# A change to a kernel

A Trainium2 kernel in raw Bass for eight cores. Each change is traced through the code before it is run; then its result is given, and at the end why.

## The inputs

From the reference program:

~~~python
kernel_name = 'mk_conv_seq_d4_conv_nchw16_3e5210'
~~~

The reference program's inputs, by name, type and shape, before any split over the cores:

~~~text
x: float32 [8, 16, 512, 512]
L0_conv_w1: float32 [16, 16, 3, 3]
L0_conv_b1: float32 [16]
L0_conv_w2: float32 [16, 16, 3, 3]
L0_conv_b2: float32 [16]
L1_conv_w1: float32 [16, 16, 3, 3]
L1_conv_b1: float32 [16]
L1_conv_w2: float32 [16, 16, 3, 3]
L1_conv_b2: float32 [16]
L2_conv_w1: float32 [16, 16, 3, 3]
L2_conv_b1: float32 [16]
L2_conv_w2: float32 [16, 16, 3, 3]
L2_conv_b2: float32 [16]
L3_conv_W1: float32 [1, 32]
L3_conv_b1: float32 [32]
L3_conv_W2: float32 [32, 16]
L3_conv_b2: float32 [16]
L3_conv_c: float32 []
L3_conv_L_multiplier: float32 []
L3_conv_init_L: float32 []
~~~

## The kernel

This version passes the check below.

~~~python
from contextlib import ExitStack
import numpy as np
import concourse.bass as bass
from concourse import mybir
ALU = mybir.AluOpType
ACT = mybir.ActivationFunctionType
F32 = mybir.dt.float32
CORES = 8
P = 128
IMAGES, CH, ROWS, COLS = 8, 16, 512, 512
Q = 32
HALF = 64
STEPS = 32
CONVS = 6
HIDDEN = 32
EPS = 1e-6
WIDTH = COLS + 2
PLANE = COLS // 2
TILES = 4
SHARED = (0,)
TURNED = (0, 0, 1, 1, 0, 0, 1)
NEAR = (3, 3, 3, 2, 2, 3)
FAR = (5, 3, 4, 2, 5, 3)
SUMS = 3
PAIR_SUMS = 2
ODD, EVEN = (PLANE + 1, 1, PLANE + 2), (0, PLANE + 1, 1)
LAG = 3.0
X_LAG = 1.3
def order():
    done, ended, jobs, now = [0] * CONVS, {}, [], 0.0
    while len(jobs) < CONVS * STEPS:
        best = None
        for c in range(CONVS):
            k, L = done[c], c + 1
            if k == STEPS or (c and done[c - 1] <= min(k + 1, STEPS - 1)):
                continue
            if L < CONVS and (k >= done[L] + NEAR[L] or k >= done[L] + FAR[L]):
                continue
            if L < CONVS and L % 2 == 0 and k >= done[L + 1] + FAR[L]:
                continue
            if c == 0 and k >= done[1] + FAR[0]:
                continue
            ready = ended[c - 1, min(k + 1, STEPS - 1)] + LAG if c else X_LAG * k
            if best is None or (max(ready, now), -c) < best[:2]:
                best = (max(ready, now), -c, c, k)
        start, _, c, k = best
        now = start + (0.83 if c in SHARED else 1.0) + (0.33 if c == CONVS - 1 else 0.0)
        ended[c, k] = now
        done[c] += 1
        jobs.append((c, k))
    return jobs
JOBS = order()
SHARED_TURNS = {job: n for n, job in enumerate(job for job in JOBS if job[0] in SHARED)}
WARMING = 4
REACH = 256 + 4 * (STEPS - 1) + 2
TABLE = REACH + COLS
SMALL = (("conv_bias", CONVS), ("w1", 1), ("b1", 1), ("out_bias", 1), ("scalars", 3))
LARGE = (("row_index", TILES * STEPS), ("w2", Q), ("distance", TABLE))
def parity(L, f):
    return (f + TURNED[L]) % 2
def seam(c, k, h, f):
    L, t = c + 1, parity(c + 1, f)
    if (h, f // 2) == (0, 0):
        first = 4 * k + 2 * t - 6 + L
        return first == -1 if L % 2 else first in (-2, 0)
    return L == CONVS and (h, f // 2, k, t) == (1, 1, STEPS - 1, 1)
def conv_kernel(nc, x, weights, small, large, out):
    with ExitStack() as ctx:
        def sb(name, shape, dt=F32):
            return ctx.enter_context(nc.sbuf_tensor(name, shape, dt))
        def sem(name):
            return ctx.enter_context(nc.semaphore(name))
        w_sb = [sb(f"w{c}", [P, 5 if c in SHARED else 3, 2, 2, Q]) for c in range(CONVS)]
        small_sb = sb("small_sb", [P, sum(n for _, n in SMALL)])
        large_sb = sb("large_sb", [P, sum(n for _, n in LARGE)])
        parts = {}
        for held, names in ((small_sb, SMALL), (large_sb, LARGE)):
            at = 0
            for name, n in names:
                parts[name] = held[:, at:at + n]
                at += n
        bias_sb, w1, b1, out_bias, scalars = (parts[n] for n, _ in SMALL)
        row_sb, w2, dist_sb = (parts[n] for n, _ in LARGE)
        nears = [sb(f"near{L}", [P, NEAR[L], 2, WIDTH]) for L in range(CONVS)]
        fars = [sb(f"far{L}", [P, FAR[L], 2, WIDTH]) for L in range(CONVS)]
        near_sums = {L: sb(f"near_sums{L}", [P, PAIR_SUMS, 2, PLANE]) for L in SHARED}
        far_sums = {L: sb(f"far_sums{L}", [P, PAIR_SUMS, 2, PLANE]) for L in SHARED}
        shared_sb = sb("shared_sb", [P, 2, 2, PLANE])
        hidden = sb("hidden", [P, TILES, COLS])
        magnitude = sb("magnitude", [P, 4])
        final_bias = sb("final_bias", [P, 1])
        kept = [None] + [nc.dram_tensor(f"kept{L}", (2, Q, 2, WIDTH), F32, kind="Internal").ap() for L in range(1, CONVS)]
        ps = ctx.enter_context(nc.psum_tensor("ps", [P, 8, COLS], F32))
        small_in, large_in = sem("small_in"), sem("large_in")
        weights_in = [sem(f"weights_in{c}") for c in range(CONVS)]
        x_near_in = [sem(f"x_near_in{i}") for i in range(NEAR[0])]
        x_far_in = [sem(f"x_far_in{i}") for i in range(FAR[0])]
        zeros_made, padded = sem("zeros_made"), sem("padded")
        prep_v, prep_a = sem("prep_v"), sem("prep_a")
        final_bias_made = sem("final_bias_made")
        hidden_made, hidden_read = sem("hidden_made"), sem("hidden_read")
        conv_done = [sem(f"conv_done{c}") for c in range(CONVS)]
        near_made = [None] + [sem(f"near_made{L}") for L in range(1, CONVS + 1)]
        far_made = [None] + [sem(f"far_made{L}") for L in range(1, CONVS)]
        next_made = [None] + [sem(f"next_made{L}") for L in range(1, CONVS)]
        last_in = [None] + [sem(f"last_in{L}") for L in range(1, CONVS)]
        weights_made = {c: sem(f"weights_made{c}") for c in SHARED}
        near_sums_made = {c: sem(f"near_sums_made{c}") for c in SHARED}
        far_sums_made = {c: sem(f"far_sums_made{c}") for c in SHARED}
        shared_done, shared_read = sem("shared_done"), sem("shared_read")
        added = {c: sem(f"added{c}") for c in SHARED}
        kept_in = [None] + [sem(f"kept_in{L}") for L in range(1, CONVS)]
        out_stored = [sem(f"out_stored{i}") for i in range(FAR[4])]
        block = ctx.enter_context(nc.Block())
        def half(h):
            return slice(HALF * h, HALF * (h + 1))
        def quad(q):
            return slice(Q * q, Q * (q + 1))
        def near(L, k):
            return nears[L][:, k % NEAR[L], :, :]
        def far(L, k):
            return fars[L][:, k % FAR[L], :, :]
        def sums(j):
            at = 2 * (j % SUMS)
            return ps[:, at:at + 2, :]
        shared = ps[:, 2 * SUMS:2 * SUMS + 2, 0:PLANE]
        @block.sync
        def _(sp):
            def load_near(k):
                sp.dma_start(near(0, k)[:, :, 1:COLS + 1], x[k, 0]).then_inc(x_near_in[k % NEAR[0]], 16)
            def load_far(k):
                sp.dma_start(far(0, k)[:, :, 1:COLS + 1], x[k, 1]).then_inc(x_far_in[k % FAR[0]], 16)
            def keep(L):
                src, dst = near(L, 0), kept[L]
                low, high = quad(TURNED[L]), quad(2 + TURNED[L])
                sp.wait_ge(near_made[L], 1)
                if L % 2 == 0:
                    for i, (q, other) in enumerate(((low, high), (high, low))):
                        sp.dma_start(dst[i, :, 0, :], src[q, 1, :]).then_inc(kept_in[L], 16)
                        sp.dma_start(dst[i, :, 1, :], src[other, 0, :]).then_inc(kept_in[L], 16)
                else:
                    sp.dma_start(dst[0], src[high, :, :]).then_inc(kept_in[L], 16)
                    sp.dma_start(dst[1, :, 0, :], src[low, 1, :]).then_inc(kept_in[L], 16)
                    sp.dma_start(dst[1, :, 1, :], src[low, 0, :]).then_inc(kept_in[L], 16)
            def complete_last(L):
                sp.wait_ge(kept_in[L], 48 if L % 2 else 64)
                sp.wait_ge(far_made[L], STEPS)
                for i, q in enumerate((quad(TURNED[L]), quad(2 + TURNED[L]))):
                    sp.dma_start(far(L, STEPS - 1)[q, :, :], kept[L][i]).then_inc(last_in[L], 16)
            def load_weights(c):
                sp.dma_start(w_sb[c][:, 0:3, :, :, :], weights[:, c]).then_inc(weights_in[c], 16)
            load_near(0)
            load_far(0)
            load_near(1)
            load_far(1)
            load_near(2)
            load_far(2)
            load_weights(1)
            load_far(3)
            sp.wait_ge(padded, 1)
            for c, k in JOBS:
                L = c + 1
                if c == 0 and k + NEAR[0] < STEPS:
                    sp.wait_ge(conv_done[0], k + 1)
                    if 0 in SHARED:
                        sp.wait_ge(near_sums_made[0], k + 1)
                    load_near(k + NEAR[0])
                if c == 0 and k == 0:
                    load_far(4)
                elif c == 0 and k < 3:
                    load_weights(k + 1)
                elif c == 1 and k == 1:
                    sp.dma_start(large_sb[:, :], large).then_inc(large_in, 16)
                elif c == 1 and 2 <= k < 4:
                    load_weights(k + 2)
                if L < CONVS and k == 0:
                    keep(L)
                if L < CONVS and k == STEPS - 1:
                    complete_last(L)
                if c == 1 and k + FAR[0] < STEPS:
                    sp.wait_ge(conv_done[0], k + 1)
                    sp.wait_ge(near_made[2], k + 1)
                    if 0 in SHARED:
                        sp.wait_ge(far_sums_made[0], k + 1)
                    load_far(k + FAR[0])
                if L == CONVS:
                    sp.wait_ge(near_made[L], k + 1)
                    sp.dma_start(out[k], far(4, k)[:, :, 1:COLS + 1]).then_inc(out_stored[k % FAR[4]], 16)
            for i in range(FAR[4]):
                sp.wait_ge(out_stored[i], 16 * ((STEPS - 1 - i) // FAR[4] + 1))
        @block.tensor
        def _(pe):
            def position(k, to):
                pe.wait_ge(hidden_made, k + 1)
                for f in range(TILES):
                    for h in range(2):
                        mm = pe.matmul(to[quad(f), h, :], w2[half(h), :], hidden[half(h), f, :],
                                       start=True, stop=False)
                mm.then_inc(hidden_read, 1)
            def wait_near(c, k):
                if c == 0:
                    pe.wait_ge(x_near_in[k % NEAR[0]], 16 * (k // NEAR[0] + 1))
                else:
                    pe.wait_ge(near_made[c], k + 1)
            def wait_far(c, k):
                if c == 0:
                    pe.wait_ge(x_far_in[k % FAR[0]], 16 * (k // FAR[0] + 1))
                elif k == STEPS - 1:
                    pe.wait_ge(last_in[c], 32)
                else:
                    pe.wait_ge(next_made[c], k + 1)
            def wait_banks(j, c, k):
                if j >= SUMS:
                    before, at = JOBS[j - SUMS]
                    if before in SHARED:
                        pe.wait_ge(added[before], at + 1)
                    else:
                        pe.wait_ge(near_made[before + 1], at + 1)
                        if before % 2 == 0:
                            pe.wait_ge(far_made[before + 1], at + 1)
                if c in SHARED and SHARED_TURNS[c, k] > 0:
                    pe.wait_ge(shared_read, SHARED_TURNS[c, k])
            def columns(c):
                if c not in SHARED:
                    return [(i, ODD[i], 0) for i in range(3)] + [(i, EVEN[i], PLANE) for i in range(3)]
                return [None, (4, ODD[0], 0), (2, ODD[2], 0), (0, EVEN[0], PLANE), (3, EVEN[2], PLANE)]
            def conv(j, c, k):
                to, L = sums(j), c + 1
                if k == 0:
                    pe.wait_ge(weights_in[c], 16)
                    if c in SHARED:
                        pe.wait_ge(weights_made[c], 1)
                wait_banks(j, c, k)
                if L == CONVS:
                    position(k, to)
                steps = columns(c)
                for n, step in enumerate(steps):
                    for t in range(2):
                        if n == 0:
                            (wait_far if t else wait_near)(c, k)
                        if step is None:
                            pe.wait_ge(far_sums_made[c] if t else near_sums_made[c], k + 1)
                            src, first = (far_sums if t else near_sums)[c][:, k % PAIR_SUMS, :, :], 0
                            at, i, start, stop = None, 1, True, True
                        else:
                            i, first, at = step
                            src = far(c, k) if t else near(c, k)
                            start = L < CONVS and (n == 0 or steps[n - 1] is None or steps[n - 1][2] != at)
                            stop = n == len(steps) - 1 or L < CONVS and steps[n + 1][2] != at
                        for f in range(TILES):
                            if parity(L, f) != t:
                                continue
                            for h in range(2):
                                end = 1 if seam(c, k, h, f) else 0
                                tile = shared[quad(f), h, :] if at is None else to[quad(f), h, at:at + PLANE]
                                mm = pe.matmul(tile, w_sb[c][half(h), i, t, end, :],
                                               src[half(h), f // 2, first:first + PLANE], start=start, stop=stop)
                    if step is None:
                        mm.then_inc(shared_done, 1)
                mm.then_inc(conv_done[c], 1)
            pe.wait_ge(zeros_made, 1)
            for _ in range(WARMING):
                for f in range(TILES):
                    for h in range(2):
                        pe.matmul(ps[quad(f), 6 + h, :], hidden[half(h), 0, 0:Q], hidden[half(h), 0, :], start=True, stop=True)
            pe.wait_ge(padded, 1)
            for j, (c, k) in enumerate(JOBS):
                conv(j, c, k)
        @block.gpsimd
        def _(pool):
            def hand_on(L, k):
                pool.wait_ge(far_made[L], k + 1)
                pool.wait_ge(near_made[L], k + 2)
                src = near(L, k + 1)
                for q in (quad(TURNED[L]), quad(2 + TURNED[L])):
                    made = nc.gpsimd.tensor_copy(out=far(L, k)[q, :, 1:COLS + 1], in_=src[q, :, 1:COLS + 1])
                made.then_inc(next_made[L], 1)
            for L in range(CONVS):
                nc.gpsimd.memset(nears[L][:, :, :, 0:WIDTH:WIDTH - 1], 0.0)
                last = nc.gpsimd.memset(fars[L][:, :, :, 0:WIDTH:WIDTH - 1], 0.0)
            last.then_inc(padded, 1)
            pool.wait_ge(padded, 1)
            for c, k in JOBS:
                if c < CONVS - 1 and k > 0:
                    hand_on(c + 1, k - 1)
        @block.scalar
        def _(act):
            def prepare():
                act.wait_ge(prep_v, 5)
                nc.scalar.activation(dist_sb, dist_sb, ACT.Ln, bias=1.0).then_inc(prep_a, 1)
                nc.scalar.activation(row_sb, row_sb, ACT.Ln, bias=1.0).then_inc(prep_a, 1)
            def hidden_rows(k):
                if k == 0:
                    act.wait_ge(prep_v, 8)
                    act.wait_ge(prep_a, 2)
                else:
                    act.wait_ge(hidden_read, k)
                dist, rows = dist_sb.rearrange("p (o n) -> p o n", o=2), hidden.rearrange("p f (o n) -> p f o n", o=2)
                for f in range(TILES):
                    row = 256 * (f // 2) + 4 * k + 2 * parity(CONVS, f)
                    width = PLANE if k == 0 else min(PLANE, (row + P + 2) // 2)
                    at, which = (REACH - row) // 2, f * STEPS + k
                    made = nc.scalar.activation(rows[:, f, :, 0:width], dist[:, :, at:at + width], ACT.Relu,
                                                bias=b1, scale=row_sb[:, which:which + 1])
                made.then_inc(hidden_made, 1)
            def read_shared(c, k):
                n = SHARED_TURNS[c, k]
                act.wait_ge(shared_done, n + 1)
                if n >= 2:
                    before, at = list(SHARED_TURNS)[n - 2]
                    act.wait_ge(added[before], at + 1)
                nc.scalar.activation(shared_sb[:, n % 2, :, :], shared, ACT.Identity,
                                     bias=bias_sb[:, c:c + 1]).then_inc(shared_read, 1)
            def relu_level(j, c, k):
                L = c + 1
                to = near(L, k)[:, :, 1:COLS + 1]
                if c in SHARED:
                    read_shared(c, k)
                    act.wait_ge(added[c], k + 1)
                    nc.scalar.activation(to, to, ACT.Relu).then_inc(near_made[L], 1)
                    act.wait_ge(near_made[L], k + 1)
                else:
                    act.wait_ge(conv_done[c], k + 1)
                    if k >= NEAR[L]:
                        act.wait_ge(conv_done[L], k - NEAR[L] + 1)
                    if k == NEAR[L]:
                        act.wait_ge(kept_in[L], 48)
                    nc.scalar.activation(to, sums(j), ACT.Relu, bias=bias_sb[:, c:c + 1]).then_inc(near_made[L], 1)
                if k >= FAR[L]:
                    act.wait_ge(conv_done[L], k - FAR[L] + 1)
                if c in SHARED:
                    nc.scalar.activation(far(L, k)[:, :, 1:COLS + 1], to, ACT.Copy).then_inc(far_made[L], 1)
                else:
                    nc.scalar.activation(far(L, k)[:, :, 1:COLS + 1], sums(j), ACT.Relu,
                                         bias=bias_sb[:, c:c + 1]).then_inc(far_made[L], 1)
            act.dma_start(w_sb[0][:, 0:3, :, :, :], weights[:, 0]).then_inc(weights_in[0], 16)
            act.dma_start(small_sb[:, :], small).then_inc(small_in, 16)
            act.wait_ge(zeros_made, 1)
            nc.scalar.activation(magnitude[:, 3:4], hidden[:, 0, 0:1], ACT.Ln, bias=1.0)
            act.wait_ge(small_in, 16)
            act.wait_ge(padded, 1)
            for j, (c, k) in enumerate(JOBS):
                if c % 2 == 0:
                    relu_level(j, c, k)
                if c == 2 and k == 0:
                    prepare()
                if c == 4 and k == 0:
                    hidden_rows(0)
                if c == 5 and k + 1 < STEPS:
                    hidden_rows(k + 1)
        @block.vector
        def _(dve):
            def prepare():
                dve.wait_ge(large_in, 16)
                product, abs_c, threshold = magnitude[:, 0:1], magnitude[:, 1:2], magnitude[:, 2:3]
                nc.vector.tensor_tensor(product, scalars[:, 1:2], scalars[:, 2:3], ALU.mult).then_inc(prep_v, 1)
                nc.vector.scalar_tensor_tensor(out=abs_c, in0=scalars[:, 0:1], scalar=-1.0, in1=scalars[:, 0:1],
                                               op0=ALU.mult, op1=ALU.max).then_inc(prep_v, 1)
                dve.wait_ge(prep_v, 2)
                nc.vector.scalar_tensor_tensor(out=threshold, in0=product, scalar=-1.0, in1=product,
                                               op0=ALU.mult, op1=ALU.max).then_inc(prep_v, 1)
                nc.vector.tensor_scalar(dist_sb, dist_sb, abs_c, None, ALU.mult).then_inc(prep_v, 1)
                dve.wait_ge(prep_v, 3)
                nc.vector.tensor_scalar(row_sb, row_sb, threshold, abs_c, ALU.max, ALU.mult).then_inc(prep_v, 1)
            def prepare_rows():
                dve.wait_ge(prep_a, 2)
                nc.vector.tensor_scalar(row_sb, row_sb, EPS, None, ALU.add).then_inc(prep_v, 1)
                dve.wait_ge(prep_v, 6)
                nc.vector.reciprocal(row_sb, row_sb).then_inc(prep_v, 1)
                dve.wait_ge(prep_v, 7)
                nc.vector.tensor_scalar(row_sb, row_sb, w1, None, ALU.mult).then_inc(prep_v, 1)
            def weight_sums(c):
                dve.wait_ge(weights_in[c], 16)
                a_b_c = w_sb[c].rearrange("p i t e n -> p i (t e n)")
                nc.vector.tensor_tensor(a_b_c[:, 3, :], a_b_c[:, 2, :], a_b_c[:, 1, :], ALU.subtract)
                nc.vector.tensor_tensor(a_b_c[:, 4, :], a_b_c[:, 0, :], a_b_c[:, 1, :],
                                        ALU.subtract).then_inc(weights_made[c], 1)
            def pair_sums(src, to):
                return nc.vector.tensor_tensor(to, src[:, :, PLANE + 1:COLS + 1], src[:, :, 1:PLANE + 1], ALU.add)
            def input_sums(k):
                if k >= PAIR_SUMS:
                    dve.wait_ge(conv_done[0], k - PAIR_SUMS + 1)
                dve.wait_ge(x_near_in[k % NEAR[0]], 16 * (k // NEAR[0] + 1))
                pair_sums(near(0, k), near_sums[0][:, k % PAIR_SUMS, :, :]).then_inc(near_sums_made[0], 1)
                dve.wait_ge(x_far_in[k % FAR[0]], 16 * (k // FAR[0] + 1))
                pair_sums(far(0, k), far_sums[0][:, k % PAIR_SUMS, :, :]).then_inc(far_sums_made[0], 1)
            def add_shared(j, c, k):
                L = c + 1
                dve.wait_ge(conv_done[c], k + 1)
                if k >= NEAR[L]:
                    dve.wait_ge(conv_done[L], k - NEAR[L] + 1)
                if k == NEAR[L]:
                    dve.wait_ge(kept_in[L], 48)
                dve.wait_ge(shared_read, SHARED_TURNS[c, k] + 1)
                to, both = near(L, k)[:, :, 1:COLS + 1], shared_sb[:, SHARED_TURNS[c, k] % 2, :, :]
                nc.vector.tensor_tensor(to.rearrange("p s (o n) -> p s o n", o=2),
                                        sums(j).rearrange("p s (o n) -> p s o n", o=2),
                                        both.unsqueeze(2).broadcast_to((P, 2, 2, PLANE)), ALU.add).then_inc(added[c], 1)
            def residual_level(j, c, k):
                L = c + 1
                dve.wait_ge(conv_done[c], k + 1)
                if L == 2:
                    dve.wait_ge(x_far_in[k % FAR[0]], 16 * (k // FAR[0] + 1))
                elif k == STEPS - 1:
                    dve.wait_ge(last_in[L - 2], 32)
                else:
                    dve.wait_ge(next_made[L - 2], k + 1)
                if L < CONVS:
                    if k >= NEAR[L]:
                        dve.wait_ge(conv_done[L], k - NEAR[L] + 1)
                        dve.wait_ge(far_made[L], k - NEAR[L] + 1)
                    if k == NEAR[L]:
                        dve.wait_ge(kept_in[L], 64)
                else:
                    dve.wait_ge(conv_done[4], k + 1)
                old = far(L - 2, k)[:, :, 1:COLS + 1]
                to = old if L == CONVS else near(L, k)[:, :, 1:COLS + 1]
                bias = final_bias[:, 0:1] if L == CONVS else bias_sb[:, c:c + 1]
                nc.vector.scalar_tensor_tensor(out=to, in0=sums(j), scalar=bias, in1=old, op0=ALU.add,
                                               op1=ALU.add).then_inc(near_made[L], 1)
                if L < CONVS:
                    if k >= FAR[L]:
                        dve.wait_ge(conv_done[L], k - FAR[L] + 1)
                        dve.wait_ge(near_made[L + 2], k - FAR[L] + 1)
                        if L == 4:
                            dve.wait_ge(out_stored[k % FAR[4]], 16 * (k // FAR[4]))
                    dve.wait_ge(near_made[L], k + 1)
                    nc.vector.tensor_copy(out=far(L, k)[:, :, 1:COLS + 1], in_=to).then_inc(far_made[L], 1)
            nc.vector.memset(hidden[:, 0, :], 0.0).then_inc(zeros_made, 1)
            for c in SHARED:
                weight_sums(c)
            input_sums(0)
            dve.wait_ge(small_in, 16)
            nc.vector.tensor_tensor(final_bias[:, :], bias_sb[:, 5:6], out_bias, ALU.add).then_inc(final_bias_made, 1)
            dve.wait_ge(padded, 1)
            dve.wait_ge(final_bias_made, 1)
            for j, (c, k) in enumerate(JOBS):
                if c == 0 and k + 1 < STEPS:
                    input_sums(k + 1)
                if c % 2:
                    residual_level(j, c, k)
                elif c in SHARED:
                    add_shared(j, c, k)
                if c == 2 and k == 0:
                    prepare()
                if c == 3 and k == 0:
                    prepare_rows()
def tiles_of(w, c):
    w = np.transpose(w, (2, 3, 1, 0))
    L = c + 1
    pairs = np.zeros((2, 2, CH, 2, 2, 3, 2, CH), w.dtype)
    for shift in range(3):
        for pair, row_in, row_out, dy in ((0, 0, 0, 0), (0, 1, 0, 1), (0, 1, 1, 0),
                                          (1, 0, 0, 2), (1, 0, 1, 1), (1, 1, 1, 2)):
            pairs[pair, row_in, :, :, :, shift, row_out, :] = w[dy, shift][:, None, None, :]
    if L % 2:
        pairs[0, 1, :, :, 1, :, 1, :] = 0
        pairs[1, 0, :, :, 1, :, 0, :] = 0
    else:
        begins = (3 - L // 2) % 2
        pairs[0, 0, :, begins, 1, :, 0, :] = 0
        pairs[1, 1, :, 1 - begins, 1, :, 1, :] = 0
    quads = np.empty_like(pairs)
    for t in range(2):
        for pair in range(2):
            quads[(t + pair + TURNED[c]) % 2, :, :, t] = pairs[pair, :, :, t]
    return np.tile(quads.reshape(HALF, 2, 2, 3, Q).transpose(0, 3, 1, 2, 4), (2, 1, 1, 1, 1))
def kernel(**inputs):
    import concourse.bacc as bacc
    from concourse.bass_utils import run_bass_kernel_spmd
    a = {k: np.asarray(v) for k, v in inputs.items()}
    f32 = np.float32
    columns = np.concatenate([np.arange(1, COLS, 2), np.arange(0, COLS, 2)])
    def tiled(v):
        v = v[:, :, columns]
        def pairs(first):
            return np.roll(v, -first, 1).reshape(CH, 2, 2, STEPS, 2, 2, COLS).transpose(3, 1, 4, 5, 0, 2, 6)
        near = pairs(-6)
        far = np.array(near)
        far[:, :, 0] = pairs(-2)[:, :, 0]
        return np.stack([near.reshape(STEPS, P, 2, COLS), far.reshape(STEPS, P, 2, COLS)], 1)
    convs = [(a[f"L{n}_conv_w{i}"], a[f"L{n}_conv_b{i}"]) for n in range(3) for i in (1, 2)]
    w2 = np.zeros((2, 2, HIDDEN, 2, CH), f32)
    for e in range(2):
        w2[:, e, :, e, :] = a["L3_conv_W2"]
    group = P * np.arange(2)[:, None] + np.arange(2)
    places = np.concatenate([np.arange(1, TABLE, 2), np.arange(0, TABLE, 2)])
    distance = np.maximum(REACH + group.reshape(4, 1) - places, 0)
    f, k = np.arange(TILES)[:, None], np.arange(STEPS)
    rows = (256 * (f // 2) + 4 * k + 2 * parity(CONVS, f)).reshape(1, -1) + group.reshape(4, 1)
    constants = {
        "conv_bias": np.stack([np.tile(b, 8) for _, b in convs], 1),
        "w1": np.tile(a["L3_conv_W1"].reshape(HIDDEN), 4),
        "b1": np.tile(a["L3_conv_b1"], 4),
        "out_bias": np.tile(a["L3_conv_b2"], 8),
        "scalars": np.tile(np.stack([a["L3_conv_c"], a["L3_conv_L_multiplier"], a["L3_conv_init_L"]]), P),
        "row_index": np.repeat(rows.astype(f32), Q, 0),
        "w2": w2,
        "distance": np.repeat(distance.astype(f32), Q, 0),
    }
    shared = {
        "weights": np.stack([tiles_of(w, c) for c, (w, _) in enumerate(convs)], 1),
        "small": np.concatenate([constants[n].reshape(P, -1) for n, _ in SMALL], 1),
        "large": np.concatenate([constants[n].reshape(P, -1) for n, _ in LARGE], 1),
    }
    shared = {name: np.ascontiguousarray(v) for name, v in shared.items()}
    in_maps = [{"x": tiled(a["x"][n]), **shared} for n in range(CORES)]
    nc = bacc.Bacc("TRN2", target_bir_lowering=False, num_devices=1)
    aps = {name: nc.dram_tensor(name, v.shape, mybir.dt.from_np(v.dtype), kind="ExternalInput").ap()
           for name, v in in_maps[0].items()}
    out = nc.dram_tensor("out", (STEPS, P, 2, COLS), F32, kind="ExternalOutput").ap()
    conv_kernel(nc, out=out, **aps)
    results = run_bass_kernel_spmd(nc, in_maps, core_ids=list(range(CORES))).results
    images = [np.asarray(r["out"]).reshape(STEPS, 2, 2, 2, CH, 2, COLS)[:, :, ::-1 if TURNED[CONVS] else 1]
              .transpose(4, 1, 5, 0, 2, 3, 6).reshape(CH, ROWS, COLS)[:, :, np.argsort(columns)] for r in results]
    return np.stack(images)
~~~

## The check

Each version is built for the chip and then run in the instruction-level simulator with its race detector on. The run must end, and the outputs must be finite and agree with the reference within bounds. A version can fail by a data race, a semaphore race, a deadlock, NaN or inf, wrong values, a read of memory that it has not written, or a refusal by the build. The simulator fills memory that was never written with NaN and refuses most reads of bytes that still belong to an earlier tile. The race detector takes semaphore waits and drains, with what follows from them, as order. Queue order serves between TensorE's matmuls and transposes, except in the row-tile case below; on another engine it does not order a compute instruction's write after an earlier compute instruction's read, whatever the distance. It also counts as data races, when nothing orders them, two engines on one PSUM bank and 32-partition quadrant, reads included; two matmuls from different row tiles of one tiling mode into one bank and quadrant; and two Pool instructions in which different Q7 cores both read or both write the same 16 partitions, the cores being counted from each operand's start partition. A wait on an engine's compute instruction covers its earlier compute instructions. Most reads of SBUF or PSUM bytes last written under another tensor's name are refused, padding included.

## Change 1, to the kernel above

~~~diff
--- before.py
+++ after.py
@@ -17,12 +17,13 @@
 WIDTH = COLS + 2
 PLANE = COLS // 2
 TILES = 4
-SHARED = (0,)
+SHARED = (0, 2, 4)
 TURNED = (0, 0, 1, 1, 0, 0, 1)
 NEAR = (3, 3, 3, 2, 2, 3)
 FAR = (5, 3, 4, 2, 5, 3)
 SUMS = 3
 PAIR_SUMS = 2
+NEAR_SUMS = {0: 2, 2: 3, 4: 2}
 ODD, EVEN = (PLANE + 1, 1, PLANE + 2), (0, PLANE + 1, 1)
 LAG = 3.0
 X_LAG = 1.3
@@ -83,7 +84,7 @@
         row_sb, w2, dist_sb = (parts[n] for n, _ in LARGE)
         nears = [sb(f"near{L}", [P, NEAR[L], 2, WIDTH]) for L in range(CONVS)]
         fars = [sb(f"far{L}", [P, FAR[L], 2, WIDTH]) for L in range(CONVS)]
-        near_sums = {L: sb(f"near_sums{L}", [P, PAIR_SUMS, 2, PLANE]) for L in SHARED}
+        near_sums = {L: sb(f"near_sums{L}", [P, NEAR_SUMS[L], 2, PLANE]) for L in SHARED}
         far_sums = {L: sb(f"far_sums{L}", [P, PAIR_SUMS, 2, PLANE]) for L in SHARED}
         shared_sb = sb("shared_sb", [P, 2, 2, PLANE])
         hidden = sb("hidden", [P, TILES, COLS])
@@ -240,7 +241,9 @@
                             (wait_far if t else wait_near)(c, k)
                         if step is None:
                             pe.wait_ge(far_sums_made[c] if t else near_sums_made[c], k + 1)
-                            src, first = (far_sums if t else near_sums)[c][:, k % PAIR_SUMS, :, :], 0
+                            src, first = near_sums[c][:, k % NEAR_SUMS[c], :, :], 0
+                            if t:
+                                src = far_sums[c][:, k % PAIR_SUMS, :, :]
                             at, i, start, stop = None, 1, True, True
                         else:
                             i, first, at = step
@@ -279,10 +282,26 @@
                 nc.gpsimd.memset(nears[L][:, :, :, 0:WIDTH:WIDTH - 1], 0.0)
                 last = nc.gpsimd.memset(fars[L][:, :, :, 0:WIDTH:WIDTH - 1], 0.0)
             last.then_inc(padded, 1)
+            def far_pair_sums(L, k):
+                if k < STEPS - 1:
+                    pool.wait_ge(next_made[L], k + 1)
+                else:
+                    pool.wait_ge(last_in[L], 32)
+                if k >= PAIR_SUMS:
+                    pool.wait_ge(conv_done[L], k - PAIR_SUMS + 1)
+                src = far(L, k)
+                nc.gpsimd.tensor_tensor(far_sums[L][:, k % PAIR_SUMS, :, :], src[:, :, PLANE + 1:COLS + 1],
+                                        src[:, :, 1:PLANE + 1], ALU.add).then_inc(far_sums_made[L], 1)
+                pool.wait_ge(far_sums_made[L], k + 1)
             pool.wait_ge(padded, 1)
             for c, k in JOBS:
-                if c < CONVS - 1 and k > 0:
-                    hand_on(c + 1, k - 1)
+                L = c + 1
+                if L < CONVS and k > 0:
+                    hand_on(L, k - 1)
+                    if L in SHARED:
+                        far_pair_sums(L, k - 1)
+                if L in SHARED and k == STEPS - 1:
+                    far_pair_sums(L, k)
         @block.scalar
         def _(act):
             def prepare():
@@ -381,7 +400,7 @@
                 if k >= PAIR_SUMS:
                     dve.wait_ge(conv_done[0], k - PAIR_SUMS + 1)
                 dve.wait_ge(x_near_in[k % NEAR[0]], 16 * (k // NEAR[0] + 1))
-                pair_sums(near(0, k), near_sums[0][:, k % PAIR_SUMS, :, :]).then_inc(near_sums_made[0], 1)
+                pair_sums(near(0, k), near_sums[0][:, k % NEAR_SUMS[0], :, :]).then_inc(near_sums_made[0], 1)
                 dve.wait_ge(x_far_in[k % FAR[0]], 16 * (k // FAR[0] + 1))
                 pair_sums(far(0, k), far_sums[0][:, k % PAIR_SUMS, :, :]).then_inc(far_sums_made[0], 1)
             def add_shared(j, c, k):
@@ -426,9 +445,12 @@
                             dve.wait_ge(out_stored[k % FAR[4]], 16 * (k // FAR[4]))
                     dve.wait_ge(near_made[L], k + 1)
                     nc.vector.tensor_copy(out=far(L, k)[:, :, 1:COLS + 1], in_=to).then_inc(far_made[L], 1)
+                    if L in SHARED:
+                        if k >= NEAR_SUMS[L]:
+                            dve.wait_ge(conv_done[L], k - NEAR_SUMS[L] + 1)
+                        pair_sums(near(L, k), near_sums[L][:, k % NEAR_SUMS[L], :, :]).then_inc(near_sums_made[L], 1)
             nc.vector.memset(hidden[:, 0, :], 0.0).then_inc(zeros_made, 1)
-            for c in SHARED:
-                weight_sums(c)
+            weight_sums(0)
             input_sums(0)
             dve.wait_ge(small_in, 16)
             nc.vector.tensor_tensor(final_bias[:, :], bias_sb[:, 5:6], out_bias, ALU.add).then_inc(final_bias_made, 1)
@@ -445,6 +467,8 @@
                     prepare()
                 if c == 3 and k == 0:
                     prepare_rows()
+                if k == 0 and c + 1 in SHARED:
+                    weight_sums(c + 1)
 def tiles_of(w, c):
     w = np.transpose(w, (2, 3, 1, 0))
     L = c + 1
~~~

### Trace

1. Hunks in order.
 - `SHARED = (0, 2, 4)` changes tap counts, the cost in `order()`, `SHARED_TURNS`, and which branches convs 2 and 4 take.
 - `NEAR_SUMS = {0: 2, 2: 3, 4: 2}` sizes `near_sums`.
 - The PE now picks a `near_sums` or a `far_sums` slot.
 - Pool gains `far_pair_sums` for L=2 and 4, incrementing `far_sums_made[L]`.
 - `input_sums` indexes by `NEAR_SUMS[0]`.
 - `residual_level` gains `near_sums` for L=2 and 4.
 - `weight_sums(0)` stays first; `weight_sums(2)` and `(4)` move to jobs (1,0) and (3,0).

2. Space, in floats per partition.
 - Weights: 3*640 + 3*384 = 3072. Small 12. Large 128+32+894 = 1054.
 - nears: 16 slots * 1028 = 16448. fars: 22*1028 = 22616.
 - near_sums: 7*512 = 3584. far_sums: 6*512 = 3072. shared_sb 1024, hidden 2048, magnitude and final_bias 5.
 - The sum is 52935 floats, or 211740 bytes. The usable space is 224-16, about 208 KiB (the Trainium skill, SBUF page). The margin is about 1,100 bytes. Rounding each tensor up to 32 bytes costs a few hundred bytes at most, so it fits.
 - Semaphores come to about 74.

3. Arithmetic of the shared form for c=2 and 4. The odd output 2i+1 is w1(x[2i]+x[2i+1]) + (w0-w1)x[2i] + w2 x[2i+2]. Tap 4 is `0 - 1` read at `ODD[0]` (even plane), and tap 2 is at `ODD[2]`. The even output uses tap 3 = w2-w1 at `EVEN[2]` and tap 0 at `EVEN[0]`. Differences are taken over (t e n) at once, so seam weights follow too. The bias enters once, in `read_shared`, and ReLU follows the sum. Values agree.

4. PSUM flags. `shared[quad(f), h, :]` gets one matmul per bank and quadrant with start and stop. In `to`, start falls at n=1 (column 0) and n=3 (column PLANE). The second start clears bits only after the first group is complete. Row half h always goes to bank +h, so row tiles do not meet in a bank.

5. Are the derived weights ready? `weight_sums(2)` on DVE at (1,0) waits `weights_in[2]`, loaded by sync at (0,1). Job (1,0) needs done[0]>1, so (0,1) is earlier. `weight_sums(4)` at (3,0) needs the load at (1,2). Job (3,0) needs (2,1), which needs (1,2). The PE waits `weights_made[c]`, whose increment sits on the second subtraction and covers the first. DMA fills taps 0 to 2 only, DVE taps 3 and 4.

6. `near_sums` on DVE, L=2.
 - At k=0 `dve.wait_ge(near_made[L], k + 1)` precedes the far copy and the sums, so the read follows the write.
 - At k=3, slot 0 is reused after `conv_done[2] >= 1`; conv(2,0) read slot 0. At k=31, slot 1 needs conv_done 29, which is conv(2,28).
 - L=4 has two slots: k=2 waits conv_done[4] >= 1.
 - Is near(L,k) overwritten while DVE reads it? The write at k+NEAR waits `conv_done[L] >= k+1`, and that conv waited `near_sums_made >= k+1`.
 - Order: (c,k) requires done[L] >= k-NEAR+1, and `NEAR_SUMS` equals `NEAR` for L=2 and 4. The new wait adds no later job.

7. `far_pair_sums` on Pool.
 - For k<31 it waits `next_made[L] >= k+1`, so both quarter copies and, through `far_made`, the DVE copy are complete. For k=31 `last_in[L] >= 32` covers both DMAs.
 - Slot k%2 waits conv_done k-1, thus conv k-2, its last reader.
 - Overwriters of far(L,k): the DVE copy at k+FAR waits conv_done[L] k+1, which follows `far_sums_made`. The in-place output in far(4,k) waits `conv_done[4] >= k+1`. Both are ordered after the Pool read.
 - Q7 cores: copies starting at partition 32 or 96 use different cores from the 128-partition add. The GPSIMD page warns that queue order is no barrier here. `next_made` before the add, and `pool.wait_ge(far_sums_made[L], k + 1)` after it, fence both sides. For k=31 the previous call's trailing wait does so.
 - The operands are fp32 in SBUF, legal for Pool.

8. Can the Pool waits deadlock? At (1,k) the call with k-1 waits conv_done[2] >= k-2; the job rule gives done[2] >= k-2. The last call, at (1,31), waits conv_done[2] >= 30, while the rule guarantees only 29. So conv(2,29) may come after (1,31) in `JOBS`. Does anything between them need Pool work from beyond (1,31)?
 - (1,31) needs done[3] >= 28, so (3,27) is earlier, and that needs done[4] >= 26, so (4,25) is earlier.
 - (3,28) needs done[2] >= 30, so it is not between. Candidates are (4,26), whose hand-on came at (3,27), and (5,24), whose hand-on came at (4,25).
 - Only (5,25) would need the blocked hand-on at (4,26). It becomes ready 3.0 after (4,26) ends, while (2,29) is ready 3.0 after (1,30) and is unblocked. Fillers of higher c amount to (5,24) or so, 1.33, so (2,29) is chosen first. conv(2,29) needs far sum 29, made at (1,30). The wait resolves.
 - For L=4, (3,31) needs done[4] >= 30, exactly the wait.

9. Shared bank and `shared_sb`, now used by three convs. PE turn n waits `shared_read >= n`; ACT waits `shared_done >= n+1` and the `added` of turn n-2; DVE waits `shared_read >= n+1`. All three take jobs in one order, and each wait names an earlier or the same job. `wait_banks` replaces near and far waits by `added[before]`, and only DVE reads those sums now.

10. Levels 3 and 5 near slots. DVE writes, ACT applies ReLU in place after `added`, then copies to far after `near_made`. Reuse at k=NEAR waits conv_done[L] >= 1 and `kept_in` 48, matching the three odd-level DMAs. conv_done[L] carries `next_made`, hence `far_made`, so ACT's copy read is complete. Pool's read of near(L,k-NEAR) happened in the previous hand-on, covered by the same `next_made`.

11. `input_sums(k+1)` at (0,k) needs far load k+1, issued at (1,k-4). NEAR[1]=3 keeps done[1] >= k-2 at (0,k), so the changed job costs cannot break it.

12. No fault was found. The riskiest access is Pool's read of far(L,k) into `far_sums`, closed by `next_made`/`last_in` before it and by the PE's `far_sums_made` wait after it. The residual risks are the thin space margin and the final Pool wait on conv(2,29). The forecast is that this version passes.

Verdict before the run: it passes the check (chance of passing: 84 in 100).

### Result

The version passed the check. It also gave the right result on a Trainium2 chip.

## Why change 1 passed

A near version failed with a data race:

~~~text
RaceCondition: Serialization hazard (Pool instruction with Q7 core 4 reading SBUF partitions 64-79 then Pool instruction with Q7 core 0 reading SBUF partitions 64-79): the earlier instruction is Pool instruction #26 and engine Pool is only synchronized with Pool instructions through #24 when the current instruction issues; two Q7 cores both reading, or both writing, the same 16 SBUF partitions at the same time can corrupt data and hang the Pool engine (seen on trn2 hardware). Make the Pool engine wait for the earlier instruction's completion before it issues the current one.
Earlier instruction:
[cut]
~~~

From that version to this one (the hunks that bear on the fault; 5 others are left out):

~~~diff
--- before.py
+++ after.py
@@ -290,4 +293,5 @@
                 nc.gpsimd.tensor_tensor(far_sums[L][:, k % PAIR_SUMS, :, :], src[:, :, PLANE + 1:COLS + 1],
                                         src[:, :, 1:PLANE + 1], ALU.add).then_inc(far_sums_made[L], 1)
+                pool.wait_ge(far_sums_made[L], k + 1)
             pool.wait_ge(padded, 1)
             for c, k in JOBS:
~~~

The delicate access is Pool's full-height add in `far_pair_sums`, beside copies over one quad. The deciding rule comes from the message and the check's text: when nothing orders two Pool instructions, different Q7 cores must not both read, or both write, the same 16 partitions, with cores counted from the operand's start partition. The add starts at partition 0, so its core 4 reads partitions 64-79. A `hand_on` for L=1, L=4 or L=5 has `TURNED[L]` 0, and its second copy covers `quad(2)`, starting at 64, so core 0 reads those same partitions. The Trainium skill's GPSIMD page adds that consecutive Pool instructions do not order the cores.

Before the add, `next_made[L]` covers the copies. For k=31 the preceding call's trailing wait does. After the add, the `hand_on` of the reported pair itself waits only for `far_made` and `near_made`, which do not wait for the new add. The line that orders it is `pool.wait_ge(far_sums_made[L], k + 1)`. The near version lacks that line, and its message reports core 4 reading 64-79, then core 0. The pair is likely the add for L=2 followed by the `quad(2)` copy of a later `hand_on` for L=1; the message names no tensors.

The trace in hindsight. The forecast was right. Step 7 decided it: it named the Q7 hazard and closed both sides with `next_made` and the trailing `far_sums_made` wait. Its example, "copies starting at partition 32 or 96", is true for L=2 and L=3 but omits start 64 (L=1, L=4 and L=5), the start that matches the message.

Recounted and confirmed: 52935 floats, 211740 bytes, a margin of about 1,100, 74 semaphores, conv_done 29 in step 6, and 30 against a guaranteed 29 in step 8.

The result settles two doubts: the build accepted the space, and the last Pool wait on conv(2,29) resolved.

To carry over. When a full-height instruction is added to a Pool queue that also copies quads starting at other partitions, count the Q7 cores from each operand's start and, where different cores both read or both write the same 16 partitions and nothing else orders the two, require a completion wait or an explicit drain between them, on both sides of the new instruction.
